# A change to a kernel

A Trainium2 kernel in Tile for eight cores. Each change is traced through the code before it is run; then its result is given, and at the end why.

## The inputs

From the reference program:

~~~python
kernel_name = 'mk_perceiver_d1_seqx_r4_9c2898'
~~~

The reference program's inputs, by name, type and shape, before any split over the cores:

~~~text
x: bfloat16 [16, 64, 1024]
ctx_4096: bfloat16 [16, 1024, 1024]
L0_xattn_x1_scale: bfloat16 [1]
L0_xattn_x1_zp: bfloat16 [1]
L0_xattn_x2_scale: bfloat16 [1]
L0_xattn_x2_zp: bfloat16 [1]
L0_attn_Wqkv: bfloat16 [1024, 1088]
L0_attn_Wo: bfloat16 [1024, 1024]
L0_ffn_weight: bfloat16 [1024, 1024]
L0_ffn_bias: bfloat16 [1024]
L0_ffn_gate_w: bfloat16 [8, 1024]
L0_ffn_in_channel_scale: bfloat16 [8, 1024]
L0_ffn_out_channel_scale: bfloat16 [8, 1024]
~~~

## The kernel

This version passes the check below.

~~~python
import numpy as np
import ml_dtypes
import concourse.tile as tile
from concourse import mybir
from concourse.libnrt import PhysicalAddress, get_dma_mask_from_physical, logical_to_physical_core_id
F32 = mybir.dt.float32
BF = mybir.dt.bfloat16
HF = mybir.dt.float16
ALU = mybir.AluOpType
ACT = mybir.ActivationFunctionType
AX = mybir.AxisListType
ENG = mybir.EngineType
NEG = -1e30
EPS = 1e-5
MAGIC = 1024.0
def input_shard_spec():
    ax = ("core_a", "core_b", "hbm")
    return {"x": (ax, None, None), "ctx_4096": (ax, None, None), "L0_ffn_weight": (ax, None)}
def _consts():
    bf = ml_dtypes.bfloat16
    r = np.arange(64)
    mB = np.where(r[None, :] > r[:, None], NEG, 0.0)
    slopes = 2.0 ** (-0.25 * (np.arange(32) + 1.0))
    def pad(m):
        o = np.zeros((128, m.shape[1]))
        o[:m.shape[0]] = m
        return o
    dd = np.concatenate([np.eye(64), np.eye(64)], axis=1)
    bl = np.concatenate([dd, np.ones((3, 128))])
    tl = np.concatenate([dd, np.tile(np.tile(r, 2)[None, :], (3, 1))])
    bones = np.kron(np.eye(2), np.ones((64, 64)))
    main = np.concatenate([np.eye(128), pad(mB), pad(mB.T), pad(bl), pad(tl), bones, dd.T], axis=1).astype(bf)
    def split3(v):
        v = v.astype(np.float64)
        hi = v.astype(bf)
        r1 = v - hi.astype(np.float64)
        lo = r1.astype(bf)
        return np.stack([hi, lo, (r1 - lo.astype(np.float64)).astype(bf)])
    order = [hb * 4 + j for j in range(4) for hb in range(8)]
    sB = split3((slopes[order][:, None] * r[None, :]).reshape(-1))
    sT = split3(np.repeat(slopes[order], 64))
    rows = np.concatenate([sB, sT], axis=1).astype(bf)
    return main, rows
def kernel(tc, ins, outs):
    nc = tc.nc
    V, S, G, T = nc.vector, nc.scalar, nc.gpsimd, nc.tensor
    out = outs[0]
    x_d, ctx_d = ins["x"], ins["ctx_4096"]
    wqkv_d, wo_d = ins["L0_attn_Wqkv"], ins["L0_attn_Wo"]
    w_d, bias_d, gw_d = ins["L0_ffn_weight"], ins["L0_ffn_bias"], ins["L0_ffn_gate_w"]
    ics_d, ocs_d = ins["L0_ffn_in_channel_scale"], ins["L0_ffn_out_channel_scale"]
    main_np, rows_np = _consts()
    main_d = nc.inline_tensor(main_np, name="k_main")
    rows_d = nc.inline_tensor(rows_np, name="k_rows")
    with tc.tile_pool(name="sb", bufs=1) as sb, \
         tc.tile_pool(name="ps", bufs=1, space=tile.bass.MemoryType.PSUM) as ps:
        def bank(i, shape, dt=F32):
            return ps.tile(shape, dt, tag=f"bank{i}", name=f"bank{i}")
        def st(shape, dt, name):
            return sb.tile(shape, dt, name=name)
        S.preload_act_table_set("natural_log_exp_and_others")
        def load(q, o, i):
            return q.dma_start(out=o, in_=i)
        x_sb = st([128, 1024], BF, "x_sb")
        sc = st([128, 4], BF, "sc")
        main = st([128, 704], BF, "main")
        wsh = st([128, 1024], BF, "wsh")
        wqkv = st([128, 8, 1088], BF, "wqkv")
        wo = st([128, 8, 1024], BF, "wo")
        bias = st([128, 1024], BF, "bias")
        NCH, CW = 4, 256
        ctx = [st([128, 2, 8, CW], BF, f"ctx{c}") for c in range(NCH)]
        snames = ["L0_xattn_x1_scale", "L0_xattn_x1_zp", "L0_xattn_x2_scale", "L0_xattn_x2_zp"]
        pieces = [(c, k0, b) for c in range(NCH) for k0 in (0, 4) for b in range(2)]
        def load_piece(c, k0, b):
            load(nc.sync, ctx[c][:, b, k0:k0 + 4],
                 ctx_d[b, k0 * 128:(k0 + 4) * 128, c * CW:(c + 1) * CW].rearrange("(kt p) n -> p kt n", p=128))
        load(nc.sync, x_sb[:], x_d[:, :, :].rearrange("b s d -> (b s) d"))
        load(nc.gpsimd, sc[:, 1:2], ins[snames[1]][:].partition_broadcast(128))
        for i in (2, 3, 0):
            load(nc.scalar, sc[:, i:i + 1], ins[snames[i]][:].partition_broadcast(128))
        for p in pieces:
            load_piece(*p)
        cB = st([67, 32, 64], BF, "cB")
        cT = st([67, 32, 64], BF, "cT")
        gw = st([8, 1024], BF, "gw")
        ics = st([8, 1024], BF, "ics")
        ocs = st([8, 1024], BF, "ocs")
        load(nc.sync, main[:, 128:704], main_d[:, 128:704])
        load(nc.sync, gw[:], gw_d[:, :])
        load(nc.sync, cB[64:67].rearrange("p a b -> p (a b)"), rows_d[:, 0:2048])
        load(nc.sync, wsh[:], w_d[:, :])
        for k0, n in ((0, 2), (2, 2), (4, 2), (6, 1), (7, 1)):
            load(nc.sync, wqkv[:, k0:k0 + n], wqkv_d[k0 * 128:(k0 + n) * 128, :].rearrange("(kt p) n -> p kt n", p=128))
        load(nc.sync, cT[64:67].rearrange("p a b -> p (a b)"), rows_d[:, 2048:4096])
        load(nc.sync, ics[:], ics_d[:, :])
        load(nc.sync, ocs[:], ocs_d[:, :])
        wo_v = wo_d[:, :].rearrange("(g blk d) n -> g d blk n", g=4, blk=8)
        for g in range(4):
            load(nc.sync, wo[g * 32:(g + 1) * 32], wo_v[g])
        load(nc.sync, bias[:], bias_d[:].partition_broadcast(128))
        load(nc.gpsimd, main[:, 0:128], main_d[:, 0:128])
        ident = main[:, 0:128]
        blh = main[0:67, 256:384]
        tlh = main[0:67, 384:512]
        bones = main[:, 512:640]
        dd = main[:, 640:704]
        epst = st([128, 1], F32, "epst")
        vs = st([128, 2, 2, 32], BF, "vs")
        scf = st([128, 4], F32, "scf")
        s1, z1, s2, z2 = (scf[:, i:i + 1] for i in range(4))
        der = st([128, 8], F32, "der")
        inv1, inv2, zm1, zm2, s12, nsz = (der[:, i:i + 1] for i in range(6))
        bn1 = st([128, 2, 6], F32, "bn1")
        bn2 = st([128, 4, 6], F32, "bn2")
        mv1 = st([128, 2], F32, "mv1")
        mv2 = st([128, 2], F32, "mv2")
        lr1 = st([128, 2], F32, "lr1")
        lr2 = st([128, 2], F32, "lr2")
        ab = st([128, 2], F32, "ab")
        qa = st([128, 1024], HF, "qa")
        q1c = st([128, 1024], HF, "q1c")
        rs = st([128, 2], F32, "rs")
        identh = st([128, 128], HF, "identh")
        q1T = st([128, 8, 128], HF, "q1T")
        xb = st([128, 1024], F32, "xb")
        x1 = st([128, 1024], F32, "x1")
        gwT = st([128, 8, 10], BF, "gwT")
        gm = st([8, 1], F32, "gm")
        onesm = st([128, 128], BF, "onesm")
        wmine = st([128, 1024], BF, "wmine")
        wT = st([128, 1024], BF, "wT")
        wall = st([128, 8, 1024], BF, "wall")
        every = st([128, 8, 1024], BF, "every")
        mine = st([128, 1024], BF, "mine")
        xn = st([128, 1024], BF, "xn2")
        xT = st([128, 8, 128], BF, "xT2")
        dvar = st([128, 128], F32, "dvar")
        r2b = st([128, 128], F32, "r2b")
        ones32 = st([128, 128], F32, "ones32")
        wk4 = st([128, 8, 4, 32], BF, "wk4")
        qT = st([128, 8, 128], BF, "qT")
        kT = st([128, 128], BF, "kT")
        nm = st([128, 32], F32, "nm")
        dg = st([128, 4, 8, 64], BF, "dg")
        PT = st([128, 4, 8, 64], BF, "PT")
        rd = st([128, 4, 256], F32, "rd")
        aT = st([128, 8, 128], BF, "aT")
        onesb = st([128, 1], BF, "onesb")
        def rstd(lr, var, **kw):
            S.activation(lr[:, 0:1], var, ACT.Ln, bias=epst[:], **kw)
            S.activation(lr[:, 1:2], lr[:, 0:1], ACT.Exp, scale=-0.5)
            return lr[:, 1:2]
        def qscale(i, eng, lo=0, hi=4):
            c, k0, b = pieces[i]
            raw = ctx[c][:, b, k0 + lo:k0 + hi]
            if eng is not S:
                eng.tensor_scalar(raw.bitcast(HF), raw, inv2, zm2, ALU.mult, ALU.add)
            else:
                S.activation(raw.bitcast(HF), raw, ACT.Identity, bias=zm2, scale=inv2)
        def qclip(i, eng, lo=0, hi=4):
            c, k0, b = pieces[i]
            qf = ctx[c][:, b, k0 + lo:k0 + hi].bitcast(HF)
            eng.tensor_scalar(qf, qf, MAGIC, MAGIC + 255.0, ALU.max, ALU.min)
        def filler(n, o):
            for _ in range(n):
                T.matmul(o, lhsT=ident, rhs=x_sb[:, 0:256], start=True, stop=True, skip_group_check=True)
        def s1_mm(c, k0):
            for kt in range(k0, k0 + 4):
                for b in range(2):
                    T.matmul(acc[c][b * 64:(b + 1) * 64], lhsT=q1T[:, kt, b * 64:(b + 1) * 64], rhs=ctx[c][:, b, kt].bitcast(HF),
                             start=kt == 0, stop=kt == 7)
        def evac1(c):
            sl = slice(c * CW, (c + 1) * CW)
            V.scalar_tensor_tensor(x1[:, sl], acc[c][:], s12, xb[:, sl], ALU.mult, ALU.add)
        def stats1(c):
            V.bn_stats(bn2[:, c], x1[:, c * CW:(c + 1) * CW])
        with tc.manual_schedule(engines={ENG.PE, ENG.Activation, ENG.DVE}), \
             tc.collective(replica_groups=[list(range(8))], shared_outs=[wall[:], every[:]], sems=5) as cc:
            with tc.manual_schedule(engines={ENG.Pool}):
                V.memset(epst[:], EPS)
                G.memset(onesb[:], 1.0 / 1024.0)
                G.memset(onesm[:], 1.0 / 1024.0)
                G.memset(gwT[:, :, 8:9], 1.0 / 1024.0)
                G.memset(gwT[:, :, 9:10], -1.0 / 1024.0)
                G.memset(ones32[:], 1.0)
                V.memset(vs[:], 0.0)
                V.memset(vs[0:64, 0, 1], 1.0)
                V.memset(vs[64:128, 1, 1], 1.0)
                for i in range(2):
                    V.bn_stats(bn1[:, i], x_sb[:, i * 512:(i + 1) * 512])
                V.bn_aggr(mv1[:], bn1[:])
                m1, r1 = mv1[:, 0:1], rstd(lr1, mv1[:, 1:2])
                V.tensor_copy(scf[:, 2:4], sc[:, 2:4])
                V.reciprocal(inv2, s2)
                V.tensor_scalar(zm2, z2, MAGIC, None, ALU.add)
                qscale(0, V)
                qscale(1, S)
                V.tensor_copy(scf[:, 0:2], sc[:, 0:2])
                V.reciprocal(inv1, s1)
                V.tensor_scalar(zm1, z1, MAGIC, None, ALU.add)
                qclip(0, V)
                V.tensor_tensor(ab[:, 0:1], r1, inv1, ALU.mult)
                V.tensor_tensor(s12, s1, s2, ALU.mult)
                V.scalar_tensor_tensor(ab[:, 1:2], ab[:, 0:1], m1, zm1, ALU.mult, ALU.subtract)
                V.scalar_tensor_tensor(nsz, s12, -1.0, zm2, ALU.mult, ALU.mult)
                V.tensor_scalar(qa[:], x_sb[:], ab[:, 0:1], ab[:, 1:2], ALU.mult, ALU.subtract)
                qscale(2, S)
                qscale(3, G)
                V.tensor_copy(identh[:], ident)
                V.tensor_scalar(qa[:], qa[:], MAGIC, MAGIC + 255.0, ALU.max, ALU.min)
                qclip(1, V)
                V.tensor_scalar(q1c[:], qa[:], zm1, None, ALU.subtract)
                fb = bank(7, [128, 256])
                for _ in range(21):
                    T.matmul(fb[:, 0:128], lhsT=ident, rhs=ident, start=True, stop=True, skip_group_check=True)
                qt = bank(4, [128, 8, 128], HF)
                for kt in range(8):
                    T.transpose(qt[:, kt], q1c[:, kt * 128:(kt + 1) * 128], identh[:])
                filler(4, fb[:])
                qscale(4, V)
                qclip(2, V)
                qscale(5, S)
                qscale(6, S)
                qclip(4, V)
                V.tensor_copy(q1T[:, 0:4], qt[:, 0:4])
                V.tensor_copy(q1T[:, 4:8], qt[:, 4:8])
                ones = st([128, 1], HF, "ones")
                G.memset(ones[:], 1.0)
                onef = st([128, 1], F32, "onef")
                G.memset(onef[:], 1.0)
                rsp = bank(5, [128, 1])
                acc = [bank(c, [128, CW]) for c in range(NCH)]
                qclip(3, V)
                qscale(7, G)
                s1_mm(0, 0)
                for kt in range(8):
                    T.matmul(rsp[:], lhsT=q1T[:, kt], rhs=ones[:], start=kt == 0, stop=kt == 7)
                filler(2, fb[:])
                qclip(5, V)
                qclip(6, V)
                qclip(7, V)
                V.tensor_tensor(rs[:, 1:2], rsp[:], nsz, ALU.mult)
                for c in range(4):
                    sl = slice(c * 256, c * 256 + 256)
                    G.tensor_scalar(xb[:, sl], x_sb[:, sl], onef[:], rs[:, 1:2], ALU.mult, ALU.add)
                s1_mm(0, 4)
                filler(1, fb[:])
                qscale(8, S)
                qscale(9, S)
                qclip(8, V)
                s1_mm(1, 0)
                filler(1, fb[:])
                qscale(10, S)
                evac1(0)
                qclip(9, V)
                qscale(11, V)
                stats1(0)
                s1_mm(1, 4)
                filler(2, fb[:])
                qscale(12, S)
                qscale(13, G)
                evac1(1)
                qclip(10, V)
                s1_mm(2, 0)
                filler(1, fb[:])
                qclip(11, V)
                s1_mm(2, 4)
                filler(3, fb[:])
                qscale(14, S)
                gwc = st([8, 1024], BF, "gwc")
                S.activation(gwc[:], gw[:], ACT.Identity, scale=-1.0 / 1024.0, accum_out=gm[:])
                S.activation(gwc[:], gw[:], ACT.Identity, bias=gm[:])
                qclip(12, V)
                qclip(13, V)
                s1_mm(3, 0)
                qscale(15, V)
                qclip(14, V)
                qclip(15, V, 0, 2)
                qclip(15, V, 2, 4)
                evac1(2)
                stats1(1)
                s1_mm(3, 4)
                evac1(3)
                stats1(2)
                stats1(3)
                tpw = bank(7, [128, 8, 128], BF)
                for ht in range(8):
                    T.transpose(tpw[:, ht], wsh[:, ht * 128:(ht + 1) * 128], ident)
                S.copy(wT[:], tpw[:].rearrange("p a b -> p (a b)"))
                G.tensor_copy(cB[0:64], main[0:64, 128:192].unsqueeze(1).to_broadcast([64, 32, 64]))
                G.tensor_copy(cT[0:64], main[0:64, 192:256].unsqueeze(1).to_broadcast([64, 32, 64]))
            sB = []
            def sB_const(j):
                s = bank(4 + j, [128, 8, 64])
                T.matmul(s[:], lhsT=blh, rhs=cB[:, j * 8:(j + 1) * 8], start=True, stop=False, skip_group_check=True)
                sB.append(s)
            for j in range(3):
                sB_const(j)
            tpg = bank(3, [128, 8, 8], BF)
            for kt in range(8):
                T.transpose(tpg[:, kt], gwc[:, kt * 128:(kt + 1) * 128], ident[0:8, 0:8])
            S.copy(gwT[:, :, 0:8], tpg[:])
            sB_const(3)
            V.bn_aggr(mv2[:], bn2[:])
            m2 = mv2[:, 0:1]
            V.tensor_scalar(xn[:, 0:512], x1[:, 0:512], m2, None, ALU.subtract)
            V.tensor_scalar(xn[:, 512:1024], x1[:, 512:1024], m2, None, ALU.subtract)
            V.tensor_scalar(dvar[:], ident, mv2[:, 1:2], None, ALU.mult)
            r2 = rstd(lr2, mv2[:, 1:2])
            tpa = [bank(0, [128, 4, 128], BF), bank(2, [128, 4, 128], BF)]
            varb = bank(1, [128, 128])
            def x_T(kt):
                T.transpose(tpa[kt // 4][:, kt % 4], xn[:, kt * 128:(kt + 1) * 128], ident)
            for kt in range(8):
                x_T(kt)
            V.tensor_copy(xT[:, 0:4], tpa[0][:])
            V.tensor_copy(xT[:, 4:8], tpa[1][:])
            T.matmul(varb[:], lhsT=ones32[:], rhs=dvar[:], start=True, stop=True)
            S.activation(r2b[:], varb[:], ACT.Ln, bias=epst[:])
            S.activation(r2b[:], r2b[:], ACT.Exp, scale=-0.5)
            kv = bank(1, [128, 512])
            for k0, n in ((0, 2), (2, 2), (4, 2), (6, 1), (7, 1)):
                G.tensor_copy(wk4[:, k0:k0 + n], wqkv[:, k0:k0 + n, 1024:1056].unsqueeze(2).to_broadcast([128, n, 4, 32]))
            qpb = [bank(2, [128, 1, 128]), bank(0, [128, 3, 128]), bank(3, [128, 4, 128])]
            qp = [(qpb[0], 0)] + [(qpb[1], i) for i in range(3)] + [(qpb[2], i) for i in range(4)]
            def kv_mm(kt):
                T.matmul(kv[:, 0:128], lhsT=wk4[:, kt].rearrange("p a b -> p (a b)"), rhs=xT[:, kt], start=kt == 0, stop=kt == 7, skip_group_check=True)
                T.matmul(kv[:, 128:160], lhsT=xT[:, kt], rhs=wqkv[:, kt, 1056:1088], start=False, stop=kt == 7, skip_group_check=True)
            def q_mm(ms, kt):
                for m in ms:
                    T.matmul(qp[m][0][:, qp[m][1]], lhsT=wqkv[:, kt, m * 128:(m + 1) * 128], rhs=xT[:, kt],
                             start=kt == 0 and qp[m][1] == 0, stop=kt == 7, skip_group_check=True)
            for kt in range(8):
                q_mm((4, 5, 6, 7), kt)
                if kt >= 2:
                    kv_mm(kt - 2)
                if kt == 3:
                    q_mm((0, 1, 2, 3), 0)
                if kt == 5:
                    q_mm((0, 1, 2, 3), 1)
                    q_mm((0, 1, 2, 3), 2)
                    q_mm((0, 1, 2, 3), 3)
            kv_mm(6)
            kv_mm(7)
            for ms in ((1, 2, 3), (0,)):
                for kt in range(4, 8):
                    q_mm(ms, kt)
            V.scalar_tensor_tensor(kT[:], kv[:, 0:128], 32.0 ** -0.5, r2b[:], ALU.mult, ALU.mult)
            for b in range(2):
                bp = slice(b * 64, (b + 1) * 64)
                S.activation(vs[bp, b, 0], kv[bp, 128:160], ACT.Copy, scale=r2[bp])
            S.activation(wmine[:], wT[:], ACT.Sign)
            for i, (h0, n) in ((2, (4, 4)), (1, (1, 3)), (0, (0, 1))):
                V.tensor_tensor(qT[:, h0:h0 + n], qpb[i][:], r2b[:].unsqueeze(1).to_broadcast([128, n, 128]), ALU.mult)
            sT = [bank(j, [128, 8, 64]) for j in range(4)]
            def sT_const(j):
                T.matmul(sT[j][:], lhsT=tlh, rhs=cT[:, j * 8:(j + 1) * 8], start=True, stop=False, skip_group_check=True)
            for hb in (4, 5, 6, 7, 1, 2, 3, 0):
                for j in range(4):
                    for b in range(2):
                        jp, bq = slice(32 * j, 32 * j + 32), slice(64 * b, 64 * b + 64)
                        T.matmul(sB[j][bq, hb], lhsT=qT[jp, hb, bq], rhs=kT[jp, bq], start=False, stop=hb == 0,
                                 skip_group_check=True, tile_position=(32 * j, 64 * b))
            for j in range(4):
                sT_const(j)
            def sT_qk(j):
                for b in range(2):
                    jp, bq = slice(32 * j, 32 * j + 32), slice(64 * b, 64 * b + 64)
                    T.matmul(sT[j][bq], lhsT=kT[jp, bq], rhs=qT[jp, :, bq], start=False, stop=False,
                             skip_group_check=True, tile_position=(32 * j, 64 * b))
            pv = [None] * 4
            def vmax(j):
                V.tensor_reduce(nm[:, j * 8:(j + 1) * 8], sB[j][:], AX.X, ALU.max, negate=True)
            def diag(j, eng, h0, n):
                if eng is S:
                    for h in range(h0, h0 + n):
                        S.activation(dg[:, j, h], dd, ACT.Copy, scale=nm[:, j * 8 + h:j * 8 + h + 1])
                    return
                eng.tensor_tensor(dg[:, j, h0:h0 + n], dd.unsqueeze(1).to_broadcast([128, n, 64]),
                                  nm[:, j * 8 + h0:j * 8 + h0 + n].unsqueeze(2).to_broadcast([128, n, 64]), ALU.mult)
            def sub_max(j):
                T.matmul(sT[j][:], lhsT=bones, rhs=dg[:, j], start=False, stop=True, skip_group_check=True)
            def exp(j):
                S.activation(PT[:, j], sT[j][:], ACT.Exp)
            def PV(j):
                if j == 0:
                    pv[j] = (pv4[:, 0:256], bank(5, [128, 256])[:])
                else:
                    t = bank((None, 6, 7, 5)[j], [128, 512])
                    pv[j] = (t[:, 0:256], t[:, 256:512])
                for i in range(2):
                    for h in range(2):
                        for b in range(2):
                            o = h * 128 + b * 64
                            for g in range(4):
                                T.matmul(pv[j][i][g * 32:(g + 1) * 32, o:o + 64], lhsT=vs[:, b, 1 - i], rhs=PT[:, j, 2 * g + h],
                                         start=True, stop=True, skip_group_check=True, tile_position=(0, 32 * g))
            def norm(j, parts=1):
                n = 256 // parts
                sls = [slice(i * n, i * n + n) for i in range(parts)]
                for sl in sls:
                    S.activation(rd[:, j, sl], pv[j][0][:, sl], ACT.Ln)
                for sl in sls:
                    S.activation(rd[:, j, sl], rd[:, j, sl], ACT.Exp, scale=-1.0)
                for i, sl in enumerate(sls):
                    o = aT[:, j:j + 5:4] if parts == 1 else aT[:, j + 4 * i:j + 4 * i + 1]
                    V.tensor_tensor(o, pv[j][1][:, sl].rearrange("p (a b) -> p a b", b=128),
                                    rd[:, j, sl].rearrange("p (a b) -> p a b", b=128), ALU.mult)
            def Wo(c, j, ii=(0, 1), hh=(0, 4)):
                for i in ii:
                    for blk in [j + h for h in hh]:
                        T.matmul(op_of[c, i], lhsT=wo[:, blk, (2 * c + i) * 128:(2 * c + i + 1) * 128], rhs=aT[:, blk],
                                 start=blk == 0 and (i == 0 or c == 3), stop=blk == 7 and c < 3, skip_group_check=True)
            def x1_T(c, ii=(0, 1)):
                for i in ii:
                    T.matmul(op_of[c, i], lhsT=xn[:, (2 * c + i) * 128:(2 * c + i + 1) * 128], rhs=ident,
                             start=False, stop=True, skip_group_check=True)
            vmax(0)
            diag(0, G, 0, 5)
            diag(0, S, 5, 3)
            for j in range(4):
                sT_qk(j)
            vmax(1)
            diag(1, G, 2, 4)
            diag(1, S, 6, 2)
            inc = cc.remote_dma_broadcast_einops(
                wall[:], wmine[:],
                remote_sem=cc.sems[0], repeat="R p f -> S p R f")
            cc.wait_inc(cc.sems[0], inc, acquire=[wall[:]])
            vmax(2)
            diag(1, V, 0, 2)
            vmax(3)
            diag(2, G, 4, 4)
            diag(2, V, 0, 4)
            diag(3, G, 3, 5)
            diag(3, V, 0, 3)
            pv4 = bank(4, [128, 512])
            def pf(n):
                for _ in range(n):
                    T.matmul(pv4[:, 264:512], lhsT=ident, rhs=main[:, 0:248], start=True, stop=True, skip_group_check=True)
            pf(1)
            sub_max(0)
            exp(0)
            pf(2)
            sub_max(1)
            exp(1)
            pf(1)
            PV(0)
            sub_max(2)
            norm(0, 2)
            exp(2)
            PV(1)
            sub_max(3)
            exp(3)
            norm(1)
            opb = [bank((4, 1, 2, 3)[c], [128, 2, 128]) for c in range(4)]
            op7 = bank(0, [128, 128])
            op_of = {(c, i): opb[c][:, i] for c in range(4) for i in range(2)}
            op_of[3, 1] = op7[:]
            Wo(0, 0, hh=(0,))
            Wo(1, 0, hh=(0,))
            Wo(0, 0, hh=(4,))
            Wo(1, 0, hh=(4,))
            PV(2)
            norm(2)
            Wo(2, 0)
            Wo(3, 0)
            PV(3)
            norm(3)
            for c in range(4):
                Wo(c, 1)
            Wo(0, 2)
            Wo(1, 2)
            x3T = st([128, 8, 128], BF, "x3T")
            sqT = st([128, 8, 128], BF, "sqT")
            Wo(0, 3)
            Wo(1, 3)
            Wo(2, 2)
            Wo(2, 3)
            for i in range(2):
                Wo(3, 2, (i,))
                Wo(3, 3, (i,))
                x1_T(3, (i,))
            lg = bank(6, [128, 10])
            ss = bank(7, [128, 1])
            def logit(c):
                for kt in (2 * c, 2 * c + 1):
                    T.matmul(lg[:], lhsT=x3T[:, kt], rhs=gwT[:, kt], start=kt == 0, stop=kt == 7)
            def sumsq(c):
                for kt in (2 * c, 2 * c + 1):
                    T.matmul(ss[:], lhsT=sqT[:, kt], rhs=onesb[:, 0:1], start=kt == 0, stop=kt == 7)
            def evac(eng, k2, src):
                (S.copy if eng is S else V.tensor_copy)(x3T[:, k2], src)
            def square(eng, k2):
                eng.tensor_tensor(sqT[:, k2], x3T[:, k2], x3T[:, k2], ALU.mult)
            def evac_add(c):
                k2 = slice(2 * c, 2 * c + 2)
                V.tensor_tensor(x3T[:, k2], opb[c][:], xT[:, k2], ALU.add)
            evac_add(0)
            square(G, slice(0, 2))
            evac_add(1)
            S.activation(sqT[:, 2:4], x3T[:, 2:4], ACT.Square)
            evac_add(2)
            evac(S, 6, op_of[3, 0])
            square(V, slice(4, 6))
            square(V, 6)
            evac(S, 7, op_of[3, 1])
            S.activation(sqT[:, 7], op_of[3, 1], ACT.Square)
            mb = bank(1, [128, 128])
            def mean(c):
                for kt in (2 * c, 2 * c + 1):
                    T.matmul(mb[:], lhsT=onesm[:], rhs=x3T[:, kt], start=kt == 0, stop=kt == 7)
            x2t = bank(5, [128, 8, 128], BF)
            ff = bank(2, [128, 256])
            logit(0)
            logit(1)
            sumsq(0)
            sumsq(1)
            mean(0)
            mean(1)
            logit(2)
            sumsq(2)
            logit(3)
            sumsq(3)
            mean(2)
            mean(3)
            for kt in range(8):
                T.transpose(x2t[:, kt], x3T[:, kt], ident)
            r3t = st([128, 2], F32, "r3t")
            nvar, r3 = r3t[:, 0:1], r3t[:, 1:2]
            nmx = st([128, 2], F32, "nmx")
            lgr = st([128, 8], BF, "lgr")
            E_ = st([128, 8], BF, "E_")
            Z = st([128, 4], F32, "Z")
            mbs = st([128, 128], BF, "mbs")
            V.tensor_scalar(nvar, lg[:, 8:9], lg[:, 9:10], EPS, ALU.mult, ALU.add)
            S.activation(r3, ss[:], ACT.Ln, bias=nvar)
            S.activation(r3, r3, ACT.Exp, scale=-0.5)
            V.tensor_reduce(nmx[:, 0:1], lg[:, 0:8], AX.X, ALU.max, negate=True)
            lgs = st([128, 8], F32, "lgs")
            V.tensor_scalar(lgs[:], lg[:, 0:8], nmx[:, 0:1], None, ALU.add)
            S.copy(mbs[:], mb[:])
            V.tensor_scalar(lgr[:], lgs[:], r3, None, ALU.mult)
            x2b = st([128, 1024], BF, "x2b")
            def resid(half):
                sl = slice(half * 512, half * 512 + 512)
                V.scalar_tensor_tensor(x2b[:, sl], x2t[:, half * 4:half * 4 + 4].rearrange("p a b -> p (a b)"), m2, bias[:, sl],
                                       ALU.add, ALU.add)
            x3c = st([128, 8, 128], BF, "x3c")
            for h in range(2):
                V.tensor_tensor(x3c[:, 4 * h:4 * h + 4], x3T[:, 4 * h:4 * h + 4], mbs[:].unsqueeze(1).to_broadcast([128, 4, 128]), ALU.subtract)
            rp = bank(3, [8, 128], BF)
            T.transpose(rp[:], lgr[:], ident)
            filler(2, ff[:])
            ET = st([8, 128], BF, "ET")
            S.activation(ET[:], rp[:], ACT.Exp)
            S.activation(E_[:], lgr[:], ACT.Exp, accum_out=Z[:, 0:1])
            V.reciprocal(Z[:, 1:2], Z[:, 0:1])
            G.tensor_scalar(Z[:, 3:4], r3, Z[:, 1:2], Z[:, 1:2], ALU.mult, ALU.mult)
            xsT = st([128, 8, 128], BF, "xsT")
            isp = [bank(0, [128, 2, 128]), bank(2, [128, 2, 128]), bank(1, [128, 4, 128])]
            for kt in (0, 1, 4, 5, 6, 7, 2, 3):
                o = isp[2][:, kt - 4] if kt >= 4 else isp[kt // 2][:, kt % 2]
                T.matmul(o, lhsT=ics[:, kt * 128:(kt + 1) * 128], rhs=ET[:], start=True, stop=True)
            isb = st([128, 4, 128], BF, "isb")
            S.copy(isb[:, 0:2], isp[2][:, 0:2])
            S.copy(isb[:, 2:4], isp[2][:, 2:4])
            for q in range(4):
                k2 = slice(2 * q, 2 * q + 2)
                V.tensor_tensor(xsT[:, k2], isp[q][:] if q < 2 else isb[:, 2 * q - 4:2 * q - 2], x3c[:, k2], ALU.mult)
            osc = st([128, 1024], F32, "osc")
            def oscale(half):
                sl = slice(half * 512, half * 512 + 512)
                osp = bank(4 if half == 0 else 3, [128, 512])
                T.matmul(osp[:], lhsT=ET[:], rhs=ocs[:, sl], start=True, stop=True)
                S.activation(osc[:, sl], osp[:], ACT.Copy, scale=Z[:, 3:4])
            resid(0)
            oscale(0)
            tmp = st([128, 1024], BF, "tmp")
            for c in range(4):
                sl = slice(c * 256, c * 256 + 256)
                y = bank((6, 7, 0, 1)[c], [128, 2, 128])
                for kt in range(8):
                    T.matmul(y[:], lhsT=xsT[:, kt], rhs=wall[:, 2 * c:2 * c + 2, kt * 128:(kt + 1) * 128], start=kt == 0, stop=kt == 7)
                V.tensor_tensor(tmp[:, sl], y[:].rearrange("p a b -> p (a b)"), osc[:, sl], ALU.mult)
                V.tensor_tensor(mine[:, sl], tmp[:, sl], x2b[:, sl], ALU.add)
                if c == 1:
                    oscale(1)
                    resid(1)
            outv = out[:, :, :].rearrange("(r b) s d -> (b s) r d", r=8)
            for arm in tc.SwitchCoreId([ENG.Pool, ENG.SP], n=128):
                rank = arm.logical % 8
                root = PhysicalAddress.from_phys(
                    logical_to_physical_core_id(arm.logical - rank, arm.node_id_4), node_id=arm.node_id_4)
                if rank == 0:
                    cc.wait_entry_barrier(synchronizes=[every[:]])
                    for c in range(4):
                        sl = slice(c * 256, c * 256 + 256)
                        mask = 0
                        tot = 0
                        for r in range(1, 8):
                            ph = logical_to_physical_core_id(arm.logical + r, arm.node_id_4)
                            tot += bin(get_dma_mask_from_physical(ph, int(arm) % 128)).count("1")
                        if c == 0:
                            nc.sync.dma_start(out=outv[:, 0, sl], in_=mine[:, sl])
                            sl1 = slice(256, 512)
                            nc.sync.dma_start(out=outv[:, 0, sl1], in_=mine[:, sl1])
                        elif c > 1:
                            nc.sync.dma_start(out=outv[:, 0, sl], in_=mine[:, sl])
                        cc.wait_inc(cc.sems[1 + c], tot, acquire=[every[:, :, sl]])
                        nc.sync.dma_start(out=outv[:, 1:8, sl], in_=every[:, 1:8, sl])
                else:
                    m = get_dma_mask_from_physical(int(arm) % 128, root.phys)
                    for c in range(4):
                        sl = slice(c * 256, c * 256 + 256)
                        cc.remote_dma(every[:, rank, sl], mine[:, sl], remote_sem=cc.sems[1 + c],
                                      pid=root.pnc, routing_id=root.rid, dma_engine_mask=m)
~~~

## The check

Each version is built for the chip and then run in the instruction-level simulator with its race detector on. The run must end, and the outputs must be finite and agree with the reference within bounds. A version can fail by a data race, a semaphore race, a deadlock, NaN or inf, wrong values, a read of memory that it has not written, or a refusal by the build. The simulator fills memory that was never written with NaN and refuses most reads of bytes that still belong to an earlier tile. Tile gives a tile its slot at its first write; tiles of one tag take their slots in the order in which the code first writes them, while other ready work may be reordered; a deadlock over slots is found when the kernel is built. The race detector takes semaphore waits and drains, with what follows from them, as order. Queue order serves between TensorE's matmuls and transposes, except in the row-tile case below; on another engine it does not order a compute instruction's write after an earlier compute instruction's read, whatever the distance. It also counts as data races, when nothing orders them, two engines on one PSUM bank and 32-partition quadrant, reads included; two matmuls from different row tiles of one tiling mode into one bank and quadrant; and two Pool instructions in which different Q7 cores both read or both write the same 16 partitions, the cores being counted from each operand's start partition. A wait on an engine's compute instruction covers its earlier compute instructions. Most reads of SBUF or PSUM bytes last written under another tensor's name are refused, padding included.

## Change 1, to the kernel above

~~~diff
--- before.py
+++ after.py
@@ -346,13 +346,13 @@
             for ms in ((1, 2, 3), (0,)):
                 for kt in range(4, 8):
                     q_mm(ms, kt)
-            V.scalar_tensor_tensor(kT[:], kv[:, 0:128], 32.0 ** -0.5, r2b[:], ALU.mult, ALU.mult)
+            G.scalar_tensor_tensor(kT[:], kv[:, 0:128], 32.0 ** -0.5, r2b[:], ALU.mult, ALU.mult)
             for b in range(2):
                 bp = slice(b * 64, (b + 1) * 64)
                 S.activation(vs[bp, b, 0], kv[bp, 128:160], ACT.Copy, scale=r2[bp])
             S.activation(wmine[:], wT[:], ACT.Sign)
             for i, (h0, n) in ((2, (4, 4)), (1, (1, 3)), (0, (0, 1))):
-                V.tensor_tensor(qT[:, h0:h0 + n], qpb[i][:], r2b[:].unsqueeze(1).to_broadcast([128, n, 128]), ALU.mult)
+                (G if h0 == 0 else V).tensor_tensor(qT[:, h0:h0 + n], qpb[i][:], r2b[:].unsqueeze(1).to_broadcast([128, n, 128]), ALU.mult)
             sT = [bank(j, [128, 8, 64]) for j in range(4)]
             def sT_const(j):
                 T.matmul(sT[j][:], lhsT=tlh, rhs=cT[:, j * 8:(j + 1) * 8], start=True, stop=False, skip_group_check=True)
~~~

### Trace

1. The diff has two places in one hunk.
   - The write of `kT[:]` from `kv[:, 0:128]` and `r2b[:]` moves from `V` (VectorE) to `G` (GpSimd). It touches SBUF tiles `kT` and `r2b`, and `kv`, which is tag `bank1`.
   - In the `qT` loop, the trip with `h0 == 0` moves from `V` to `G`. It touches `qT[:, 0:1]`, `qpb[0]` (tag `bank2`) and `r2b`. The trips with `h0` 4 and 1 stay on `V`.
   - No shape, tag, semaphore or index changes.

2. Memory of each operand in the first place. `kv = bank(1, [128, 512])`, and `bank` calls `ps.tile(shape, dt, tag=f"bank{i}", ...)`. The pool `ps` is opened with `space=tile.bass.MemoryType.PSUM`. The shape is 128 partitions by 512 F32, 2048 bytes, one full bank. `kv[:, 0:128]` is therefore a PSUM read of 512 bytes per partition. `r2b = st([128, 128], F32, "r2b")` and `kT = st([128, 128], BF, "kT")` come from pool `sb`, which is SBUF.

3. Question: may the engine behind `G` read that operand? `G` is bound by `V, S, G, T = nc.vector, nc.scalar, nc.gpsimd, nc.tensor`, so it is GpSimd. The Trainium skill's page "PSUM — Partial Sum Buffer" says that GpSimd has no read or write path into PSUM, and that an instruction of that engine with a PSUM operand fails the back end's verifier. Nothing in the line copies `kv` to SBUF first. The operand is illegal.

4. Second place, trips by hand.
   - Trip `(2, (4, 4))`: `h0 = 4`, engine `V`, source `qpb[2]`, tag `bank3`, shape [128, 4, 128]. Unchanged and legal, one PSUM input and one SBUF input.
   - Trip `(1, (1, 3))`: `h0 = 1`, engine `V`, source `qpb[1]`, tag `bank0`. Unchanged.
   - Trip `(0, (0, 1))`: `h0 = 0`, engine `G`, source `qpb[0] = bank(2, [128, 1, 128])`, PSUM again. The other input is the broadcast `r2b` with n = 1, so shapes agree at [128, 1, 128]. The shapes close, but the memory does not: this is a second PSUM operand on GpSimd.

5. Do other uses of `G` in the passing code read PSUM, which would contradict step 3?
   - `G.tensor_scalar(xb[:, sl], x_sb[:, sl], onef[:], rs[:, 1:2], ...)` reads only SBUF; `rs` itself was filled by `V` from `rsp`.
   - `qscale(.., G)` works on `ctx`, SBUF.
   - `diag(.., G, ..)` reads `dd` and `nm`, both SBUF.
   - `square(G, ...)` reads `x3T`, SBUF, after `V` has evacuated `opb`.
   - `G.tensor_scalar(Z[:, 3:4], r3, ...)` reads SBUF.
   Every PSUM source in the kernel goes through `V` or `S`. The two moved lines are the only exceptions, so the constraint is respected everywhere else.

6. Ordering. Question: would the moved instructions race if they were let through? The outer `tc.manual_schedule(engines={ENG.PE, ENG.Activation, ENG.DVE})` leaves semaphores to Tile, which tracks accesses by tile. The `kT` readers are the `sB` matmuls with `rhs=kT[jp, bq]` and `sT_qk`; the `sB` matmuls that read `qT[:, 0]` come last in the order `(4, 5, 6, 7, 1, 2, 3, 0)`. Tile would place waits from Pool to PE for both. The next `bank1` and `bank2` tiles are `sT[1]` and `sT[2]`, first written by `sT_const` after those matmuls, and their releases would follow the Pool readers. No race or slot cycle appears from this.

7. Values. The arithmetic is the same: `kv * 32.0 ** -0.5 * r2b`, and `qpb[0] * r2b`. F32 inputs with bf16 output are unchanged, so nothing numerical is altered before the engine rule applies.

8. Weighing. The fault of steps 3 and 4 is certain on every schedule, and it concerns the instruction itself rather than its timing. It is met while the kernel is being built, before the simulator executes anything; the `kT` line comes first in code order and the `h0 == 0` trip repeats it. The forecast is a refusal by the build for a GpSimd operand in PSUM.

Verdict before the run: the build refuses it (chance of passing: 2 in 100).

### Result

The version was refused by the build.

~~~text
ValueError: I-550: Engine Pool is invalid for TensorScalarPtr instruction. Must be DVE. A scalar_tensor_tensor runs only on the Vector engine (DVE), and the compiler refuses the program. Use nc.vector.scalar_tensor_tensor
~~~

## Trying a fix

Message I-550 says that engine Pool is invalid for TensorScalarPtr and that scalar_tensor_tensor runs only on DVE. The change set this off at the line `G.scalar_tensor_tensor(kT[:], kv[:, 0:128], ...)`, the only such call on `G`. It is an opcode rule; steps 3 and 4 found a different fault, still hidden behind it: `kv` and `qpb[0]` are PSUM tiles, which GpSimd cannot read. A repair must supply a form that Pool accepts and SBUF operands at both moved places, while GpSimd keeps the multiplications by `r2b`. ScalarE can evacuate both sources to F32 tiles, with the factor 32.0 ** -0.5 folded into the `kv` copy; `G.tensor_tensor`, already used in `diag`, does the rest. Evacuation on ScalarE keeps the moved work off VectorE.

~~~diff
--- before.py
+++ after.py
@@ -347,5 +347,7 @@
                 for kt in range(4, 8):
                     q_mm(ms, kt)
-            G.scalar_tensor_tensor(kT[:], kv[:, 0:128], 32.0 ** -0.5, r2b[:], ALU.mult, ALU.mult)
+            kvs = st([128, 128], F32, "kvs")
+            S.activation(kvs[:], kv[:, 0:128], ACT.Copy, scale=32.0 ** -0.5)
+            G.tensor_tensor(kT[:], kvs[:], r2b[:], ALU.mult)
             for b in range(2):
                 bp = slice(b * 64, (b + 1) * 64)
@@ -353,5 +355,9 @@
             S.activation(wmine[:], wT[:], ACT.Sign)
             for i, (h0, n) in ((2, (4, 4)), (1, (1, 3)), (0, (0, 1))):
-                (G if h0 == 0 else V).tensor_tensor(qT[:, h0:h0 + n], qpb[i][:], r2b[:].unsqueeze(1).to_broadcast([128, n, 128]), ALU.mult)
+                qsrc = qpb[i]
+                if h0 == 0:
+                    qsrc = st([128, 1, 128], F32, "qs0")
+                    S.copy(qsrc[:], qpb[i][:])
+                (G if h0 == 0 else V).tensor_tensor(qT[:, h0:h0 + n], qsrc[:], r2b[:].unsqueeze(1).to_broadcast([128, n, 128]), ALU.mult)
             sT = [bank(j, [128, 8, 64]) for j in range(4)]
             def sT_const(j):
~~~

Both Pool instructions become tensor_tensor over SBUF, so the opcode refusal and the hidden PSUM refusal both close. Tile orders the ScalarE copies after the matmuls and before the Pool reads, and the later `bank1` and `bank2` tiles after the copies. The two new tiles add 1024 bytes per partition, against roughly 187 KB in use of about 208 KiB. All Pool operands start at partition 0. The small remaining risk is Pool's automatic ordering around the collective. Chance of passing: 88 in 100.

The patched version passed the check.

The run confirms that the build accepts both patched lines and that the check passes; it was not run on a chip. The patch cures the fault, and GpSimd keeps both multiplications by `r2b`. It gives up Pool's direct evacuation: ScalarE gains two copies, and each Pool multiplication waits for one. Neither hunk was tested alone.

## Why change 1 failed

The deciding rule comes from the message: a `scalar_tensor_tensor` exists only on VectorE, wherever its operands lie. Before the change, each printed call of it stood on `V`, which can also read PSUM, so the `kT` line and the three `qT` trips were legal. The PSUM rule of step 3 is a second, separate rule that both moved places break; no run reported it, so whether the build would have stopped the `h0 == 0` trip stays untested.

On a chip. The build refuses this version, so no program exists and nothing reaches a chip.

The trace in hindsight. The forecast of a refusal was right, but by a different rule from the one reported. Steps 3 and 4 rest on PSUM operands, which the skill page supports; step 8 forecasts "a refusal by the build for a GpSimd operand in PSUM", and the reported reason is the engine of the instruction. Step 3 tested only the operand's memory and did not ask whether Pool has the instruction. The list in step 5 shows no `G.scalar_tensor_tensor`, a clue that it passed over. Step 6 concerns direct Pool readers of PSUM and was never put to a run: in the patched version ScalarE reads both banks, and the two moved Pool instructions read only the SBUF tiles `kvs`, `qs0` and `r2b`.

To carry over. When an instruction is moved to GpSimd, check first that the engine accepts that instruction at all, `scalar_tensor_tensor` being Vector only, and then that no operand lies in PSUM.
